# A change to a kernel

A Trainium2 kernel in raw Bass. Each change is traced through the code before it is run; then its result is given, and at the end why.

## The inputs

From the reference program:

~~~python
kernel_name = 'mk_recurrent_d2_jaxref_r8_273d60'
~~~

The reference program's inputs, by name, type and shape:

~~~text
L0_attn_x: float32 [2, 1024, 128]
L0_attn_w_qkv: float32 [128, 3072]
L0_attn_b_qkv: float32 [3072]
L0_attn_w_out: float32 [1024, 128]
L0_attn_b_out: float32 [128]
L0_ffn_router_w: float32 [128, 16]
L0_ffn_router_bias: float32 [16]
L0_ffn_expert_gate_w: float32 [15, 128, 64]
L0_ffn_expert_up_w: float32 [15, 128, 64]
L0_ffn_expert_down_w: float32 [15, 64, 128]
L0_ffn_conv_w: float32 [64, 128, 3]
L0_ffn_shared_up_w: float32 [128, 64]
L0_ffn_shared_down_w: float32 [64, 128]
L1_attn_gamma: float32 [128]
L1_attn_w_qkv: float32 [128, 3072]
L1_attn_w_out: float32 [1024, 128]
L1_ffn_w1_w: float32 [512, 128]
L1_ffn_w1_s: float32 [512]
L1_ffn_w2_w: float32 [512, 128]
L1_ffn_w2_s: float32 [512]
L1_ffn_h1_w: float32 [512, 512]
L1_ffn_h1_s: float32 [512]
L1_ffn_h2_w: float32 [512, 512]
L1_ffn_h2_s: float32 [512]
L1_ffn_w3_w: float32 [128, 512]
L1_ffn_w3_s: float32 [128]
~~~

## The kernel

This version passes the check below. Parts that the changes do not touch are left out, as marked.

~~~python
import math
from contextlib import ExitStack
import concourse.bass as bass
from concourse import mybir
F32 = mybir.dt.float32
F32R = mybir.dt.float32r
ACT = mybir.ActivationFunctionType
ALU = mybir.AluOpType
AX_X = mybir.AxisListType.X
P = 128
SEQS, LEN = 2, 1024
TOKENS = SEQS * LEN
CH = 512
CHUNKS = TOKENS // CH
HALVES = LEN // CH
HEADS, HD = 16, 64
PAIRS = HEADS // 2
STEPS = SEQS * PAIRS
KT = LEN // P
TT = CH // P
EXPERTS = 16
# ... lines 22 to 26 left out
HEAD_W = {"wo": (PAIRS, P), "bq": (2, PAIRS), "bk": (HEADS,), "bv": (HEADS,), "pos": (LEN,), "mask_h": (P,)}
# ... lines 28 to 33 left out
LO = 32
KB = 1024
W_QK = 2 * P
W_V = W_QK + P
class Place:
    def __init__(self, nc, ctx, tag=""):
        self.nc, self.ctx, self.tag = nc, ctx, tag
    def sb(self, name, shape, dt=F32):
        return self.ctx.enter_context(self.nc.sbuf_tensor(self.tag + name, shape, dt))
    def ps(self, name, shape):
        return self.ctx.enter_context(self.nc.psum_tensor(self.tag + name, shape, F32))
    def sem(self, name):
        return self.ctx.enter_context(self.nc.semaphore(self.tag + name))
# ... lines 47 to 49 left out
class Region:
    def __init__(self, nc, start, tag=""):
        self.nc, self.at, self.tag = nc, -(-start // 32) * 32, tag
    def sb(self, name, shape, dt=F32):
        t = self.nc.alloc_sbuf_tensor_at(self.tag + name, shape, dt, offset=self.at)
        self.at += -(-4 * math.prod(shape[1:]) // 32) * 32
        return t
class Const:
    pass
def tile(t):
    return slice(t * P, t * P + P)
def load_head(act, a, w, s_mask, s_bias):
    act.dma_start(w.mask_h[:, :], a["mask"].rearrange("(t h) n -> h t n", h=HEADS)).then_inc(s_mask, 16)
    for s in range(SEQS):
        rows = slice(HD * s, HD * s + HD)
        act.dma_start(w.bk[rows, :], a["bkv0"][0:HD, :]).then_inc(s_bias, 16)
        act.dma_start(w.pos[rows, :], a["pos"][0:HD, :]).then_inc(s_bias, 16)
    for s in range(SEQS):
        rows = slice(HD * s, HD * s + HD)
        for odd in range(2):
            of = slice(HD * odd, HD * odd + HD)
            act.dma_start(w.bq[rows, odd, :], a["bq0"][of, :]).then_inc(s_bias, 16)
BIASES = 4 * SEQS + SEQS
def first_norm(nc, c, a, x, xn, eps, weights_t, moe_raw, moe_w, sel_raw, sel, w, room, at, bank,
# ... lines 74 to 94 left out
    centred, squares = ([room.sb(f"{n}{i}", [P, CH]) for i in range(2)] for n in ("cen", "sq"))
    norm, inverse = (room.sb(n, [P, 2, TT]) for n in ("norm", "inv"))
    s_x = [at.sem(f"s_x{i}") for i in range(CHUNKS)]
    s_ident, s_cols, s_wq, s_wkv, s_wo, s_mask, s_bias, s_l, s_raw = (
        at.sem(n) for n in ("s_ident", "s_cols", "s_wq", "s_wkv", "s_wo0", "s_mask0", "s_bias", "s_l", "s_raw"))
    s_fill, s_mean, s_cen, s_sq, s_var, s_sd, s_rs, s_spread, s_cur = (
        at.sem(n + "0") for n in ("s_fill", "s_mean", "s_cen", "s_sq", "s_var", "s_sd", "s_rs", "s_spread", "s_cur"))
    s_logits, s_lg, s_whi, s_parts, s_route, s_rex, s_turn, s_wt, s_pad = (
        at.sem(n) for n in ("s_logits", "s_lg", "s_whi0", "s_parts", "s_route", "s_rex", "s_turn", "s_wt", "s_pad"))
# ... lines 104 to 106 left out
    PARTS = len(SPLIT)
    ROUTE = {n: i + 1 for i, n in enumerate(("sh0", "sh", "sm", "rsm", "pr", "m8", "m8b", "rep", "two", "two_eps",
                                             "rtwo", "mask", "wt", "cw", "hi", "lo"))}
    MEAN, VAR, SPREAD, LOGITS, TURNED = {0: 2, 1: 3}, 2, {3: 2, 4: 3}, 5, {10: 0, 11: 1, 12: 2, 13: 3}
    def part(t, i):
        size = t.shape[1] // PARTS
        return t[:, i * size:(i + 1) * size]
# ... lines 114 to 117 left out
    def sync(sp):
        for i in ORDER[0:2]:
            sp.dma_start(x[:, i, :], a["x"][:, i * CH:i * CH + CH]).then_inc(s_x[i], 16)
# ... lines 121 to 125 left out
        for i in ORDER[2:]:
            sp.dma_start(x[:, i, :], a["x"][:, i * CH:i * CH + CH]).then_inc(s_x[i], 16)
# ... lines 128 to 156 left out
    def tensor(pe, i):
# ... lines 158 to 170 left out
        elif i in SPREAD:
# ... lines 172 to 181 left out
        else:
            pe.wait_ge(s_route, ROUTE["lo"])
# ... lines 184 to 192 left out
        elif i in SPREAD:
# ... lines 194 to 196 left out
        elif i in TURNED:
# ... lines 198 to 210 left out
    def scalar(act, i):
        if i in MEAN:
            scalar_square(act, MEAN[i])
        elif i == VAR:
            act.wait_ge(s_var, CHUNKS)
            act.activation(norm[:, :, :].rearrange("r p t -> r (p t)"), bank[0][:, 0:2 * TT], ACT.Sqrt, bias=eps[:, :])\
               .then_inc(s_sd, 1)
        elif i == LOGITS + 1:
            act.wait_ge(s_route, ROUTE["sh"])
            act.activation(ex[:, :, :], ex[:, :, :], ACT.Exp).then_inc(s_rex, 1)
        elif i in TURNED:
            k = TURNED[i]
            act.wait_ge(s_turn, k + 1)
            act.activation(weights_t[:, k, :], bank[0], ACT.Copy).then_inc(s_wt, 1)
    def vector_centre(dve, p):
# ... lines 226 to 228 left out
        dve.tensor_tensor(centred[p % 2][:, :], x[:, ORDER[p], :], bank[p if p < 2 else 0], ALU.subtract).then_inc(s_cen, 1)
# ... lines 230 to 247 left out
        elif i in SPREAD:
# ... lines 249 to 254 left out
    def vector(dve, i):
        if i == LOGITS + 1:
# ... lines 257 to 259 left out
            dve.tensor_tensor(ex[:, :, :], lg[:, :, :], wide(top), ALU.subtract).then_inc(s_route, 1)
# ... lines 261 to 290 left out
        elif i == LOGITS + 5:
# ... lines 292 to 296 left out
            dve.wait_ge(s_route, ROUTE["hi"])
            dve.tensor_tensor(cm[:, :, LO:LO + EXPERTS].bitcast(F32R), cw[:, :, :], cm[:, :, E], ALU.subtract)\
# ... lines 299 to 309 left out
    def gpsimd(pool, i):
        if i == 0:
            pool.wait_ge(s_cur, 2)
            pool.tensor_copy(xn[:, 1:CHUNKS:HALVES, 0:HALO], xn[:, 0:CHUNKS:HALVES, CH:CH + HALO])
        if i not in SPLIT:
            return
        j = SPLIT.index(i)
        if j == 0:
            pool.wait_ge(s_raw, 16 * (len(moe_raw) + 1))
        pool.tensor_copy(part(sel, j), part(sel_raw, j))
        for n, (hi, _) in moe_w.items():
            d = pool.tensor_copy(part(hi, j), part(moe_raw[n], j))
        d.then_inc(s_whi, 1)
        pool.wait_ge(s_whi, j + 1)
        for n, (hi, lo) in moe_w.items():
            d = pool.tensor_tensor(part(lo, j), part(moe_raw[n], j), part(hi, j).bitcast(F32), ALU.subtract)
# ... lines 326 to 333 left out
def head_attention(nc, c, xn, w, f, room, at, banks, s_oc):
    s = Const()
    BLK = 128
    BLOCKS = LEN // BLK
    GROUPS, G = 8, 8
    TURN = GROUPS * G
    TURNS = LEN // TURN
    UNIT = 4
    QU = HEADS // UNIT
    UNITS = 3 * QU
    s.TURNS = TURNS
# ... lines 345 to 362 left out
    s_same = at.sem("s_same")
    s_pj, s_qk, s_vo, s_kb = (at.sem(n) for n in ("s_pj", "s_qk", "s_vo", "s_kb"))
    s_score, s_mul, s_red, s_vt, s_vtc, s_wide, s_o = (
        at.sem(n) for n in ("s_score", "s_mul", "s_red", "s_vt", "s_vtc", "s_wide", "s_o"))
    s_top, s_sub, s_ex, s_sum, s_rec, s_prob, s_pt, s_ptc, s_y, s_yc = (
        at.sem(n) for n in ("s_top", "s_sub", "s_ex", "s_sum", "s_rec", "s_prob", "s_pt", "s_ptc", "s_y", "s_yc"))
    def rows(seq):
        return slice(HD * seq, HD * seq + HD)
# ... lines 371 to 374 left out
    FIRST, EACH = 2 * QU, UNITS // 2
    def units(i, of):
        all_units = [divmod(FIRST + i * EACH + u, UNITS) for u in of]
        return [(b, u) for b, u in all_units if b < BLOCKS]
    def tensor_project(pe, b, u):
# ... lines 380 to 392 left out
        for j in range(UNIT):
# ... lines 394 to 400 left out
            for seq in range(SEQS):
                at_token = HALO + b % TT * BLK
                mm = pe.matmul(pj_ps[n % 2][rows(seq), j, :], lhs,
                               xn[:, seq * HALVES + b // TT, at_token:at_token + BLK],
                               start=True, stop=True, skip_group_check=True)
        mm.then_inc(s_pj, 1)
    def tensor_scores(pe, i, half):
# ... lines 408 to 415 left out
        for g in range(GROUPS // 2):
            of = i % 2 * GROUPS + half * GROUPS // 2 + g
            for seq in range(SEQS):
                mm = pe.matmul(s_ps[half][:, seq, tile(g)], q[i // 2 % 2][rows(seq), of, :, :],
                               k[i // 2 % 2][rows(seq), :, of * G:of * G + G], start=True, stop=True)
# ... lines 421 to 429 left out
    def tensor_turn(pe, n):
        pe.wait_ge(s_prob, n + 1)
        pe.wait_ge(s_mul, 2 * min(n + 2, TURNS))
        if n == TURNS - 1:
            pe.wait_ge(s_ptc, n)
        for seq in range(SEQS):
            mm = pe.transpose(p_ps[:, tile(seq)], prob[n % 2][:, seq, :, :], c.ident[:, :])
        mm.then_inc(s_pt, 1)
    def tensor_out(pe, n, r, part):
        if part == 0:
# ... lines 440 to 447 left out
        for t in (2 * part, 2 * part + 1):
            for seq in range(SEQS):
                for odd in range(2):
                    mm = pe.matmul(o_ps[r][rows(odd), t, seq, :], vt[n % 2][:, r * G // 2 + t, rows(seq)],
                                   wide[r][:, seq, t, PAIRS * odd:PAIRS * odd + PAIRS, :],
                                   start=True, stop=True, skip_group_check=True)
        if part:
# ... lines 455 to 462 left out
    def tensor_begin(pe):
        for u in range(FIRST):
# ... lines 465 to 519 left out
    def vector_begin(dve):
        dve.wait_ge(f.s_bias, 16 * BIASES)
        for u in range(FIRST):
# ... lines 523 to 547 left out
    def vector_last(dve):
        n = TURNS - 1
        dve.wait_ge(s_top, n + 1)
        dve.tensor_tensor(ex[n % 2][:, :, :, :], sc[n % 2][:, :, :, :], over_heads(top[n % 2]), ALU.subtract)\
# ... lines 552 to 572 left out
    def scalar_out(act, n, r):
# ... lines 574 to 576 left out
        act.activation(o[:, r * G // 2:r * G // 2 + G // 2, :, :, :].rearrange("r t s p g -> r (t s p g)"),
                       o_ps[r][:, :, :, :].rearrange("r t s n -> r (t s n)"), ACT.Copy).then_inc(s_oc, 1)
    def scalar_values(act, i, half):
# ... lines 580 to 582 left out
        act.activation(vt[i % 2][:, half * G // 2:half * G // 2 + G // 2, :].rearrange("r t n -> r (t n)"), x_ps[half],
                       ACT.Copy).then_inc(s_vtc, 1)
# ... lines 585 to 587 left out
    def scalar_turned(act, n):
        if n >= 1:
            act.wait_ge(s_wide, 2 * n)
        act.wait_ge(s_pt, n + 1)
        act.activation(pt[:, :, :, :].rearrange("r s h t -> r (s h t)"), p_ps, ACT.Copy).then_inc(s_ptc, 1)
    def scalar_y(act, n):
        act.wait_ge(s_y, n + 1)
        tokens = c.y[:, :].rearrange("r (s b o g t) -> r s b o g t", s=SEQS, t=G, g=GROUPS, o=BLK // TURN)
        act.activation(tokens[:, :, n // 2, n % 2, :, :].rearrange("r s g t -> r t s g"),
                       y_ps.rearrange("r s n -> r (s n)").rearrange("r (t s g) -> r t s g", s=SEQS, t=G),
                       ACT.Copy).then_inc(s_yc, 1)
    def scalar(act, i):
        if i == 0:
            act.wait_ge(f.s_bias, 16 * BIASES)
        if i >= 1:
            scalar_exp(act, i - 1)
        for b, u in units(i, (0, 1, 2, 3)):
            scalar_project(act, b, u)
        if i >= 2:
            scalar_out(act, i - 2, 0)
        for b, u in units(i, (4, 5)):
            scalar_project(act, b, u)
        if i >= 2:
            scalar_out(act, i - 2, 1)
        scalar_values(act, i, 0)
        scalar_values(act, i, 1)
        if i >= 1:
            scalar_turned(act, i - 1)
        if i >= 2:
            scalar_y(act, i - 2)
        f.scalar(act, i)
# ... lines 619 to 639 left out
    def gpsimd(pool, i):
        n = i - 1
        if 0 <= n:
            pool.wait_ge(s_top, n + 1)
            pool.tensor_tensor(ex[n % 2][:, :, :, :], sc[n % 2][:, :, :, :], over_heads(top[n % 2]), ALU.subtract)\
# ... lines 645 to 666 left out
def experts(nc, c, f, head, x, xn, xr, xr_hi, xr_lo, eps, weights_t, moe_w, sel, at, only, keep):
    s = Const()
    banks = at.banks(*((n, [P, CH]) for n in ("g_ps0", "u_ps0", "g_ps1", "u_ps1", "w_ps0", "w_ps1", "y_ps", "n_ps")))
    g_ps, u_ps, w_ps = ([banks[i][:, :] for i in of] for of in ((0, 2), (1, 3), (4, 5)))
    y_ps, n_ps = (t[:, :] for t in banks[6:])
    x_hi, x_lo = ([only.sb(f"xm_{part}{i}", [P, HALO + CH], F32R) for i in range(2)] for part in ("hi", "lo"))
    sg, su = ([only.sb(f"{n}{i}", [P, CH]) for i in range(2)] for n in ("sg", "su"))
    RING = 4
    h = [only.sb(f"h{i}", [P, CH]) for i in range(RING)]
    h_hi, h_lo = ([only.sb(f"h{i}{part}", [P, CH], F32R) for i in range(RING)] for part in ("hi", "lo"))
    gcol = keep.sb("gcol", [P, 1])
    own, gate, res, new = (keep.sb(n, [P, CH]) for n in ("own", "gate", "res", "new"))
    centred, squares, rsquares = (keep.sb(n, [P, CH]) for n in ("n1cen", "n1sq", "r1sq"))
    norm, inverse, rnorm, rclip, rinverse = (keep.sb(n, [P, TT]) for n in ("n1norm", "n1inv", "r1norm", "r1clip", "r1inv"))
    s_g, s_u, s_w, s_sg, s_su, s_h, s_hhi, s_hlo, s_y = (
        at.sem(n) for n in ("s_g", "s_u", "s_w", "s_sg", "s_su", "s_h", "s_hhi", "s_hlo", "s_y"))
    s_xhi, s_xlo, s_w8, s_own, s_sum, s_gate, s_gated, s_new = (
        at.sem(n) for n in ("s_xhi", "s_xlo", "s_w8", "s_own", "s_sum", "s_gate", "s_gated", "s_new"))
    s_mean, s_cen, s_sq, s_var, s_sd, s_rs, s_spread, s_xn = (
        at.sem(n) for n in ("s_mean", "s_cen", "s_sq", "s_var", "s_sd", "s_rs", "s_spread", "s_xn"))
    s_rsq, s_rvar, s_rsd, s_rclip, s_rrs, s_rspread, s_xr, s_xrhi, s_xrlo = (
        at.sem(n) for n in ("s_rsq", "s_rvar", "s_rsd", "s_rclip", "s_rrs", "s_rspread", "s_xr", "s_xrhi", "s_xrlo"))
    s_gcol = at.sem("s_gcol")
# ... lines 690 to 699 left out
    now = slice(HALO, HALO + CH)
    def tensor_norm(pe, kn, name):
        if name == "mean":
            if kn == 0:
                pe.wait_ge(head.s_yc, head.TURNS)
# ... lines 705 to 730 left out
    def scalar_norm(act, kn, name):
# ... lines 732 to 746 left out
        elif name == "xr_hi":
            act.wait_ge(s_xr, kn + 1)
            act.activation(xr_hi[:, kn, :], xr[:, kn, :], ACT.Copy).then_inc(s_xrhi, 1)
    def vector_norm(dve, kn, name):
# ... lines 751 to 754 left out
        elif name == "gated":
            dve.wait_ge(s_gate, kn + 1)
            dve.scalar_tensor_tensor(out=new[:, :], in0=c.y[:, kn * CH:kn * CH + CH], scalar=c.cols[:, 0:1],
# ... lines 758 to 761 left out
        elif name == "cen":
            dve.wait_ge(s_mean, kn + 1)
            dve.tensor_tensor(centred[:, :], x[:, kn, :], n_ps, ALU.subtract).then_inc(s_cen, 1)
# ... lines 765 to 781 left out
        elif name == "xr_lo":
            dve.wait_ge(s_xrhi, kn + 1)
            dve.tensor_tensor(xr_lo[:, kn, :], xr[:, kn, :], xr_hi[:, kn, :].bitcast(F32), ALU.subtract)\
               .then_inc(s_xrlo, 1)
    def tensor_gates(pe, n):
        def product(to, w, e, k, cut, first, last):
            hi, lo = hi_lo(w, e)
            pe.matmul(to, hi, x_hi[k % 2][:, cut], start=first, stop=False)
            pe.matmul(to, lo, x_hi[k % 2][:, cut], start=False, stop=False)
            return pe.matmul(to, hi, x_lo[k % 2][:, cut], start=False, stop=last)
# ... lines 792 to 796 left out
        if n == 1:
            pe.wait_ge(head.s_vtc, 2 * head.TURNS)
        if n >= 2:
            pe.wait_ge(s_sg, n - 1)
        mm = product(g_ps[n % 2], "wg", e, k, now, True, e < EPAIRS - 1)
        if e == EPAIRS - 1:
            product(g_ps[n % 2], "wc", 0, k, slice(0, CH), False, False)
            mm = product(g_ps[n % 2], "wc", 1, k, slice(1, 1 + CH), False, True)
# ... lines 805 to 808 left out
    def tensor_weights(pe, n):
# ... lines 810 to 812 left out
        if n == 1:
            pe.wait_ge(head.s_ptc, head.TURNS)
# ... lines 815 to 817 left out
    def tensor(pe, n):
# ... lines 819 to 823 left out
        if 0 <= t < ALL:
            k_y, e_y = t // EPAIRS, t % EPAIRS
            if t == 0:
                pe.wait_ge(head.s_oc, 2 * head.TURNS - 1)
# ... lines 828 to 830 left out
            hi, lo = hi_lo("wd", e_y)
            r = t % RING
            pe.matmul(y_ps, hi, h_hi[r][:, :], start=e_y == 0, stop=False)
            pe.matmul(y_ps, lo, h_hi[r][:, :], start=False, stop=False)
            pe.matmul(y_ps, hi, h_lo[r][:, :], start=False, stop=e_y == EPAIRS - 1).then_inc(s_y, 1)
# ... lines 836 to 841 left out
    def scalar_x(act):
        act.activation(x_hi[0][:, :], xn[:, 0, :], ACT.Copy).then_inc(s_xhi, 1)
    def scalar(act, n):
        k, e = n // EPAIRS, n % EPAIRS
        if n < ALL:
            if n >= 2:
                act.wait_ge(s_su, n - 1)
            act.wait_ge(s_g, n + 1)
            act.activation(sg[n % 2][:, :], g_ps[n % 2], ACT.Silu).then_inc(s_sg, 1)
        t = n - 1
        if 0 <= t < ALL:
            r = t % RING
            if t >= RING:
                act.wait_ge(s_y, t - RING + 1)
            act.wait_ge(s_h, t + 1)
            act.activation(h_hi[r][:, :], h[r][:, :], ACT.Copy).then_inc(s_hhi, 1)
        if e == 2 and k + 1 < CHUNKS:
            if k >= 1:
                act.wait_ge(s_u, k * EPAIRS)
            act.activation(x_hi[(k + 1) % 2][:, :], xn[:, k + 1, :], ACT.Copy).then_inc(s_xhi, 1)
        kn, names = norms(n)
        for name in names:
            scalar_norm(act, kn, name)
    def vector_x(dve):
        dve.wait_ge(s_xhi, 1)
        dve.tensor_tensor(x_lo[0][:, :], xn[:, 0, :], x_hi[0][:, :].bitcast(F32), ALU.subtract).then_inc(s_xlo, 1)
# ... lines 868 to 888 left out
    def gpsimd(pool, n):
        k, e = n // EPAIRS, n % EPAIRS
        t = n - 1
        if 0 <= t < ALL:
# ... lines 893 to 896 left out
            pool.tensor_tensor(h_lo[r][:, :], h[r][:, :], h_hi[r][:, :].bitcast(F32), ALU.subtract).then_inc(s_hlo, 1)
        if e == 2 and k + 1 < CHUNKS:
            pool.wait_ge(s_xhi, k + 2)
            pool.tensor_tensor(x_lo[(k + 1) % 2][:, :], xn[:, k + 1, :], x_hi[(k + 1) % 2][:, :].bitcast(F32),
                               ALU.subtract).then_inc(s_xlo, 1)
# ... lines 902 to 906 left out
    s.s_cen, s.s_sd, s.s_xn, s.s_rsd, s.s_xr, s.s_xrlo = s_cen, s_sd, s_xn, s_rsd, s_xr, s_xrlo
    return s
def second_attention(nc, c, head, e, a, xr, xr_hi, xr_lo, early, pairs, late, at):
    s = Const()
    w_raw = early.sb("w_raw", [P, PAIRS, W_V])
    wo = early.sb("wo", [P, PAIRS, P])
    diag = early.sb("diag_all", [P, LEN])
    q_max = early.sb("q_max", [P, LEN], F32R)
    minus = early.sb("minus", [P, P], F32R)
# ... lines 916 to 923 stand in the diff
    acc = late.sb("acc", [P, HALVES, 2, CH])
    o_sum, rden, o_n = (late.sb(n, [P, HALVES, CH]) for n in ("o_sum", "rden", "o_n"))
    st_ps, mx_ps, o_ps, pj_ps = at.banks(("st_ps", [P, 2, 2, CH]), ("mx_ps", [P, 2, CH]), ("o_ps", [P, CH]),
                                         ("pj_ps", [P, CH]))
    s_fill, s_rowfill, s_w, s_wo, s_whi, s_wlo = (
        at.sem(n) for n in ("s_fill", "s_rowfill", "s_w1", "s_wo", "s_whi1", "s_wlo"))
    s_pj, s_first = at.sem("s_pj"), at.sem("s_first")
    s_st, s_exp, s_acc, s_pv = (at.sem(n) for n in ("s_st", "s_exp", "s_acc", "s_pv"))
# ... lines 932 to 937 stand in the diff
    INVERT = {(6, 0): (0, 0, 0), (6, 1): (0, 1, 0), (0, 0): (0, 2, -1), (1, 0): (0, 3, -1),
              (2, 0): (1, 0, -1), (2, 1): (1, 1, -1), (4, 0): (1, 2, -1), (4, 1): (1, 3, -1)}
    QK = (("qk", 0, 0), ("qk", 1, 0), ("qk", 1, 1), ("qk", 0, 1))
    BEFORE = (QK[0], QK[1], QK[2], ("tr", 1), QK[3], ("v", 0), ("out", 1), ("tr", 0))
    AFTER = {1: ("den", 1), 2: ("out", 0), 5: ("den", 0), 6: ("v", 1)}
    AHEAD = {**{u: 1 for u in QK}, ("v", 0): 1, ("v", 1): 1, ("tr", 0): 1, ("tr", 1): 0, ("den", 0): 0,
             ("den", 1): -1, ("out", 0): -1, ("out", 1): -1}
    MX = [(i, keys) for first in (0, TT) for keys in range(2) for i in range(first, first + TT)]
    LAST = CHUNKS - 1
# ... lines 947 to 949 left out
    def before(m, b):
        q = m + AHEAD[BEFORE[b]]
        return (q, BEFORE[b]) if 0 <= q < STEPS else None
    def after(m, b):
# ... lines 954 to 956 left out
        return (q, AFTER[b]) if 0 <= q < STEPS else None
    def norm_at(m, b):
        return [(LAST, ("norm", n)) for n in NORMS_AT.get((m, b), ()) if n in ("mean", "var", "spread", "rvar", "rspread")]
    turns = [(0, QK[2]), (0, QK[3]), (0, ("v", 0)), (0, ("v", 1)), (0, ("tr", 0))]
    turns += [u for m in range(STEPS + 1) for b in range(BATCHES)
# ... lines 962 to 964 left out
    def maximum(m, b, second):
        n = 2 * (BATCHES * (m + 1) + b - 3) + second
        return (n // 16, n % 16) if 0 <= n < 16 * STEPS else None
    def half_of(half):
        return slice(half * CH, half * CH + CH)
    def rows(h):
        return slice(HD * h, HD * h + HD)
    def chunk(q, half):
        return q // PAIRS * HALVES + half
    def sync(sp):
        sp.wait_ge(head.s_yc, head.TURNS)
# ... lines 976 to 982 left out
    def bank_free(pe, turn):
# ... lines 984 to 987 left out
        if u[0] == "qk":
            pe.wait_ge(s_lo, 4 * q + QK.index(u) + 1)
# ... lines 990 to 1007 left out
    def tensor_unit(pe, q, u):
        p = q % PAIRS
        to = pj_ps[:, :]
        if (q, u) == (0, QK[0]):
            pe.wait_ge(e.s_sg, e.ALL - 1)
            to = st_ps[:, 0, 0, :]
        elif (q, u) == (0, QK[1]):
# ... lines 1015 to 1018 left out
        if u[0] == "qk":
            _, t, half = u
            if u == QK[0] and q < PAIRS:
                pe.wait_ge(s_wlo, q + 1)
            if u == QK[0] and q % PAIRS == 0:
                pe.wait_ge(e.s_xrlo, chunk(q, 1) + 1)
            hi, lo = xr_hi[:, chunk(q, half), :], xr_lo[:, chunk(q, half), :]
            pe.matmul(to, w_hi[:, p, tile(t)], hi, start=True, stop=False)
            pe.matmul(to, w_hi[:, p, tile(t)], lo, start=False, stop=False)
            mm = pe.matmul(to, w_lo[:, p, tile(t)], hi, start=False, stop=True)
        elif u[0] == "v":
            for i in range(TT):
                for h in range(2):
                    mm = pe.matmul(pj_ps[rows(h), tile(i)], xr[:, chunk(q, u[1]), i * P + h * HD:i * P + h * HD + HD],
                                   w_raw[:, p, W_QK:W_V], start=True, stop=True, skip_group_check=True)
        elif u[0] == "tr":
            pe.wait_ge(s_row, 2 * q + u[1] + 1)
            for h in range(2):
                mm = pe.matmul(pj_ps[rows(h), 0:P], mx_row[:, h, :], c.ident[:, :], start=True, stop=True,
                               skip_group_check=True)
        elif u[0] == "den":
            half = u[1]
            pe.wait_ge(s_acc, ADDS * q + 7 * (half + 1))
            for h in range(2):
                mm = pe.matmul(pj_ps[rows(h), :], c.ones[:, 0:HD], acc[:, half, h, :],
                               start=True, stop=True, skip_group_check=True)
        else:
# ... lines 1046 to 1049 left out
            for h in range(2):
                mm = pe.matmul(pj_ps[rows(h), :], wo[:, p, rows(h)], o_n[:, half, :], start=True, stop=True,
                               skip_group_check=True)
        mm.then_inc(s_first if q == 0 and u in QK[:2] else s_pj, 1)
    def maxima_banks(q, n):
        return st_ps[:, 2 - n % 3, :, :] if q == 0 and n < 8 and n % 3 else mx_ps[:, :, :]
    def tensor_maxima(pe, q, n):
        i, keys = MX[n]
        if n in (0, 4, 8):
            pe.wait_ge(s_hi, 4 * q + {0: 2, 4: 3, 8: 4}[n])
        if q == 0 and n < 3:
# ... lines 1061 to 1063 left out
            elif n == 2:
                pe.wait_ge(s_lo, 2)
        elif q == 0 and n < 8:
            pe.wait_ge(s_mxr, n - 2)
        else:
            pe.wait_ge(s_mxr, 16 * q + n)
        to = maxima_banks(q, n)
        for h in range(2):
            mm = pe.matmul(to[:, h, :], q_hi[q % 2][rows(h), tile(i)], k_hi[q % 2][rows(h), half_of(keys)],
                           start=True, stop=True)
        mm.then_inc(s_mx, 1)
    def tensor_scores(pe, m, slot):
# ... lines 1076 to 1093 stand in the diff
        if slot == 0:
            pe.wait_ge(s_v, 2 * m + 2)
        if j == 0:
            if m or half:
                pe.wait_ge(s_osum, 2 * m + half)
            else:
                pe.wait_ge(e.s_sum, CHUNKS)
        pe.wait_ge(s_exp, 16 * m + slot + 1)
        for h in range(2):
            mm = pe.matmul(o_ps[rows(h), :], v_cur[:, m % 2, j, rows(h)], prob[:, (16 * m + slot) % RING, h, :],
                           start=(j == 0), stop=(j == KT - 1), skip_group_check=True)
        mm.then_inc(s_pv, 1)
    def tensor_begin(pe):
        tensor_unit(pe, 0, QK[0])
        tensor_unit(pe, 0, QK[1])
        e.tensor(pe, e.ALL)
        tensor_unit(pe, 0, QK[2])
# ... lines 1111 to 1114 left out
        tensor_unit(pe, 0, QK[3])
# ... lines 1116 to 1124 left out
    def tensor(pe, m, b):
# ... lines 1126 to 1128 left out
        if m < STEPS:
# ... lines 1130 to 1138 left out
        if 0 <= last < 16 * STEPS:
# ... lines 1140 to 1146 left out
    def scalar_split(act, p):
        act.wait_ge(s_w, 16 * PAIRS)
        act.activation(w_hi[:, p, :], w_raw[:, p, 0:W_QK], ACT.Copy).then_inc(s_whi, 1)
    def qk_bank(q, u):
        return st_ps[:, 0, u[1], :] if q == 0 and u in QK[:2] else pj_ps[:, :]
    def scalar_unit(act, q, u):
        if u[0] == "qk":
            _, t, half = u
            if u == QK[0] and q >= 2:
                act.wait_ge(s_st, 16 * (q - 1))
            if q == 0 and u in QK[:2]:
                act.wait_ge(s_first, t + 1)
# ... lines 1159 to 1164 stand in the diff
            act.wait_ge(s_pj, count_of[q, u])
            act.activation(v_cur[:, q % 2, TT * u[1]:TT * u[1] + TT, :],
                           pj_ps[:, :].rearrange("p (t n) -> p t n", t=TT), ACT.Copy).then_inc(s_v, 1)
        elif u[0] == "den":
            half = u[1]
            if q:
# ... lines 1171 to 1176 stand in the diff
        act.wait_ge(s_pv, 16 * q + KT * (half + 1))
        act.activation(o_sum[:, half, :], o_ps[:, :], ACT.Copy).then_inc(s_osum, 1)
    def scalar_begin(act):
        scalar_unit(act, 0, QK[0])
        scalar_unit(act, 0, QK[1])
# ... lines 1182 to 1187 stand in the diff
        scalar_unit(act, 0, ("v", 1))
    def scalar(act, m, b):
        if m < STEPS:
            for slot in (2 * b, 2 * b + 1):
                n = 16 * m + slot
                act.wait_ge(s_st, n + 1)
                if n >= RING:
                    old = n - RING
                    act.wait_ge(s_pv, old + 1)
                    act.wait_ge(s_acc, ADDS * (old // 16) + 7 * (old % 16 // KT) + max(1, old % KT))
                act.activation(prob[:, n % RING, :, :], st_ps[:, slot % 2, :, :], ACT.Exp, scale=SCALE).then_inc(s_exp, 1)
        for name in NORMS_AT.get((m, b), ()):
# ... lines 1200 to 1205 stand in the diff
            scalar_keep(act, m - 1, 1)
        if after(m, b):
            scalar_unit(act, *after(m, b))
    def vector_start(dve):
        dve.wait_ge(head.s_yc, head.TURNS)
        dve.memset(mx_row[:, :, :], 0.0).then_inc(s_rowfill, 1)
        dve.memset(mx_part[:, :, :, :], 0.0).then_inc(s_rowfill, 1)
    def vector_split(dve, p):
        dve.wait_ge(s_whi, p + 1)
# ... lines 1215 to 1223 stand in the diff
        dve.tensor_tensor(q_max[:, half_of(half)].rearrange("p (i n) -> p i n", i=TT),
                          pj_ps[:, 0:P].unsqueeze(1).to_broadcast([P, TT, P]),
                          diag[:, half_of(half)].rearrange("p (i n) -> p i n", i=TT), ALU.mult).then_inc(s_max, 1)
    def vector_add_out(dve, q, u):
        half = u[1]
        if q % PAIRS:
            dve.wait_ge(s_out, 2 * (q - 1) + half + 1)
        dve.wait_ge(s_pj, count_of[q, u])
        y = c.y[:, q // PAIRS * LEN + half * CH:q // PAIRS * LEN + half * CH + CH]
# ... lines 1233 to 1245 left out
    def vector_invert(dve, m, b, place):
        if (b, place) not in INVERT:
            return
        half, n, ahead = INVERT[b, place]
        q = m + ahead
        if not 0 <= q < STEPS:
# ... lines 1252 to 1254 left out
        part = rden[:, half, tile(n)]
        dve.reciprocal(part, part).then_inc(s_rcp, 1)
# ... lines 1257 to 1261 left out
        dve.tensor_tensor(o_n[:, half, :], o_sum[:, half, :], rden[:, half, :], ALU.mult).then_inc(s_on, 1)
    def vector_begin(dve):
        vector_low(dve, 0, QK[0])
        vector_low(dve, 0, QK[1])
        dve.wait_ge(s_rowfill, 2)
        vector_maxima(dve, 0, 0)
        vector_maxima(dve, 0, 1)
        vector_low(dve, 0, QK[2])
        vector_maxima(dve, 0, 2)
# ... lines 1271 to 1276 stand in the diff
        vector_spread_max(dve, 0, ("tr", 0))
        vector_maxima(dve, 0, 8)
        vector_maxima(dve, 0, 9)
    def vector(dve, m, b):
        first, second = maximum(m, b, 0), maximum(m, b, 1)
        if first:
            vector_maxima(dve, *first)
        vector_invert(dve, m, b, 0)
        if b and after(m, b - 1) and AFTER[b - 1][0] == "out":
            vector_add_out(dve, *after(m, b - 1))
        for name in NORMS_AT.get((m, b), ()):
            e.vector_norm(dve, LAST, name)
        at_b = before(m, b)
        if at_b and at_b[1][0] == "tr":
            vector_spread_max(dve, *at_b)
        if second:
            vector_maxima(dve, *second)
        if at_b and at_b[1][0] == "qk":
            vector_low(dve, *at_b)
# ... lines 1296 to 1301 stand in the diff
            vector_normalize(dve, m - 1, 1)
    def gpsimd_start(pool):
        pool.wait_ge(head.s_yc, head.TURNS)
        pool.memset(diag[:, :], 0.0).then_inc(s_fill, 1)
        pool.memset(minus[:, :].bitcast(F32), -1.0).then_inc(s_fill, 1)
    def gpsimd(pool, m, slot):
        half, j = slot // KT, slot % KT
        if j == 0:
            return
# ... lines 1311 to 1327 left out
    s.V_END, s.V_HALF = count_of[STEPS - 1, ("v", 1)], count_of[PAIRS - 1, ("v", 1)]
    s.ADDS_END = ADDS * STEPS
    return s
def last_network(nc, c, e, t2, a, x, xn, out, raw, at, token_places, weight_place, pair_place, raw_place, late_place):
# ... lines 1332 to 1337 left out
    x_hi, x_lo = (pair_place.sb(n, [P, CH], F32R) for n in ("x_hi", "x_lo"))
    RING = 3
    whole = [late_place.sb(f"whole{i}", [P, CH]) for i in range(RING)]
    act_hi, act_lo = ([[place.sb(f"act{i}{m}{part}", [P, CH], F32R) for m in range(HT)]
                       for i, place in enumerate((first, late_place, late_place))]
                      for part, first in (("hi", pair_place), ("lo", raw_place)))
    sg = [raw_place.sb(f"sgm{i}", [P, CH]) for i in range(2)]
    gate, res, fin = (late_place.sb(n, [P, CH]) for n in ("gate_m", "res_m", "fin"))
    BANKS = 7
    bank = at.banks(*((f"bank{i}", [P, CH]) for i in range(BANKS + 1)))
    s_raw, s_hi_w, s_lo_w = at.sem("s_raw2"), at.sem("s_hi_w"), at.sem("s_lo_w")
    s_full = [at.sem(f"s_full{i}") for i in range(BANKS)]
    s_sg, s_t, s_a, s_hi, s_hi_a, s_lo = (at.sem(n) for n in ("s_sgm", "s_t", "s_a", "s_him", "s_hi_a", "s_lom"))
    s_xhi, s_xlo, s_last, s_gate, s_mul, s_fin, s_store = (
        at.sem(n) for n in ("s_xhim", "s_xlom", "s_last", "s_gatem", "s_mul", "s_fin", "s_store"))
# ... lines 1353 to 1357 left out
    def use(k, layer, m, second=0):
# ... lines 1359 to 1373 left out
    def sync_out(sp):
        for k in range(CHUNKS):
            sp.wait_ge(s_fin, k + 1)
            sp.dma_start(out[:, k * CH:k * CH + CH], fin[:, :]).then_inc(s_store, 16)
        sp.wait_ge(s_store, 16 * CHUNKS)
    def product(pe, to, n, t, cut, hi, lo, first, last):
        pe.matmul(to[:, :], w_hi[n][t][:, cut], hi[:, :], start=first, stop=False)
        pe.matmul(to[:, :], w_lo[n][:, t, cut], hi[:, :], start=False, stop=False)
        return pe.matmul(to[:, :], w_hi[n][t][:, cut], lo[:, :], start=False, stop=last)
    def bank_free(pe, b, n):
        if n == 0:
            if b < 4:
                pe.wait_ge(t2.s_exp, 16 * STEPS)
            elif b < 6:
                pe.wait_ge(t2.s_mxr, 16 * STEPS)
            else:
                pe.wait_ge(t2.s_osum, 2 * STEPS)
# ... lines 1391 to 1407 left out
    def tensor_hidden(pe, k, layer, m):
# ... lines 1409 to 1411 left out
        for j in range(HT):
            if k == 0 and m == 0 and j == 0:
                pe.wait_ge(s_lo_w, cut_by[w])
            if m == 0:
                pe.wait_ge(s_lo, whole_no(k, layer - 1, j) + 1)
            mm = product(pe, bank[b], w, j, tile(m), act_hi[layer - 1][j], act_lo[layer - 1][j], j == 0, j == HT - 1)
        mm.then_inc(s_full[b], 1)
    def tensor_last(pe, k):
        for j in range(HT):
            if j == 0:
                if k == 0:
                    pe.wait_ge(s_lo_w, cut_by["m3"])
                    pe.wait_ge(t2.s_out, 2 * STEPS)
                else:
                    pe.wait_ge(s_gate, k)
            pe.wait_ge(s_lo, whole_no(k, 2, j) + 1)
            mm = product(pe, bank[BANKS], "m3", j, slice(0, P), act_hi[2][j], act_lo[2][j], j == 0, j == HT - 1)
        mm.then_inc(s_last, 1)
    def scalar_split(act, i):
# ... lines 1431 to 1436 left out
        act.activation(w_hi[n][t][:, :], raw[n][:, t, :], ACT.Copy).then_inc(s_hi_w, 1)
    def gpsimd_split(pool, i):
        n, t = tiles[i]
        pool.wait_ge(s_hi_w, i + 1)
        pool.tensor_tensor(w_lo[n][:, t, :], raw[n][:, t, :], w_hi[n][t][:, :].bitcast(F32), ALU.subtract).then_inc(s_lo_w, 1)
    def scalar_cut(act, k, m):
# ... lines 1443 to 1446 left out
        act.activation(act_hi[0][m][:, :], whole[whole_no(k, 0, m) % RING][:, :], ACT.Copy).then_inc(s_hi, 1)
# ... lines 1448 to 1457 left out
    def scalar_hidden(act, k, layer, m):
        b, n = use(k, layer, m)
        w_no = whole_no(k, layer, m)
        act.wait_ge(s_lo, w_no - RING + 1)
        act.wait_ge(s_full[b], n + 1)
        act.activation(whole[w_no % RING][:, :], bank[b][:, :], ACT.Gelu, scale=col(1 + layer, m)).then_inc(s_a, 1)
# ... lines 1464 to 1468 left out
    def vector_x(dve, k):
        if k == 0:
            dve.wait_ge(t2.s_pj, t2.V_END)
            dve.wait_ge(t2.s_st, 16 * (STEPS - 1))
# ... lines 1473 to 1477 left out
        dve.tensor_tensor(x_lo[:, :], xn[:, k, HALO:], x_hi[:, :].bitcast(F32), ALU.subtract).then_inc(s_xlo, 1)
    def vector_cut(dve, k, m):
        dve.wait_ge(s_hi, k * HT + m + 1)
        dve.tensor_tensor(act_lo[0][m][:, :], whole[whole_no(k, 0, m) % RING][:, :], act_hi[0][m][:, :].bitcast(F32),
                          ALU.subtract).then_inc(s_lo, 1)
    def vector_first(dve, k, m):
        b, n = use(k, 0, m, 1)
        w_no = whole_no(k, 0, m)
        if w_no >= RING:
            dve.wait_ge(s_lo, w_no - RING + 1)
        else:
            dve.wait_ge(t2.s_st, 16 * STEPS)
        dve.wait_ge(s_full[b], n + 1)
        dve.wait_ge(s_sg, k * HT + m + 1)
        dve.scalar_tensor_tensor(out=whole[w_no % RING][:, :], in0=bank[b][:, :], scalar=col(1, m), in1=sg[m % 2][:, :],
# ... lines 1493 to 1497 left out
    def vector_hidden(dve, k, layer, m):
        w_no = whole_no(k, layer, m)
        if m == 0 and layer == 1:
# ... lines 1501 to 1503 left out
            else:
                dve.wait_ge(t2.s_pv, 16 * STEPS)
# ... lines 1506 to 1509 left out
        hi = act_hi[layer][m]
        dve.tensor_copy(hi[:, :], whole[w_no % RING][:, :]).then_inc(s_hi_a, 1)
        dve.wait_ge(s_hi_a, k * 2 * HT + (layer - 1) * HT + m + 1)
        dve.tensor_tensor(act_lo[layer][m][:, :], whole[w_no % RING][:, :], hi[:, :].bitcast(F32), ALU.subtract)\
           .then_inc(s_lo, 1)
    def vector_last(dve, k):
# ... lines 1516 to 1518 left out
        dve.tensor_tensor(res[:, :], c.y[:, k * CH:k * CH + CH], gate[:, :], ALU.mult).then_inc(s_mul, 1)
# ... lines 1520 to 1530 left out
def two_layers(nc, a, out):
    with ExitStack() as ctx:
        at = Place(nc, ctx)
# ... lines 1534 to 1539 left out
        x = at.sb("x", [P, CHUNKS, CH])
        xn = at.sb("xn", [P, CHUNKS, HALO + CH])
        eps = at.sb("eps", [P, 1])
        XR = nc.sbuf_base
        xr = at.sb("xr", [P, CHUNKS, CH])
        xr_hi, xr_lo = (at.sb(n, [P, CHUNKS, CH], F32R) for n in ("xr_hi", "xr_lo"))
        room = Region(nc, XR)
        w = Const()
        w.wq, w.wkv = room.sb("head_wq", [P, HEADS, HD]), room.sb("head_wkv", [P, HEADS, P])
        FIRST = nc.sbuf_base
        room = Region(nc, FIRST)
        weights_t = room.sb("weights_t", [CW, CHUNKS, CH], F32R)
        moe_w, moe_raw = {}, {}
        for n, size in MOE_W.items():
            hi, start = room.sb(f"{n}_hi", [P, size], F32R), room.at
            moe_w[n] = hi, room.sb(f"{n}_lo", [P, size], F32R)
            moe_raw[n] = Region(nc, start).sb(f"{n}_raw", [P, size])
        start = room.at
        sel = room.sb("sel", [CW, (EPAIRS + 1) * P], F32R)
        sel_raw = Region(nc, start).sb("sel_raw", [CW, (EPAIRS + 1) * P])
        HEAD = room.at
        room = Region(nc, HEAD, "ha_")
        banks, = at.banks(("ha_banks", [P, 8, CH]))
        s_oc = at.sem("ha_s_oc")
        first = first_norm(nc, c, a, x, xn, eps, weights_t, moe_raw, moe_w, sel_raw, sel, w, room, at,
                           [banks[:, n, :] for n in (6, 7)], s_oc)
        head = head_attention(nc, c, xn, w, first, room, Place(nc, ctx, "ha_"), banks, s_oc)
        w.wo, w.bq, w.bk, w.bv, w.pos, w.mask_h = (room.sb("head_" + n, [P, *size]) for n, size in HEAD_W.items())
# ... lines 1568 to 1574 stand in the diff
        behind = Region(nc, late.at)
        raw = {n: behind.sb(f"{n}_w", [P, of, size]) for n, (of, size) in MLP_W.items()}
# ... lines 1577 to 1583 stand in the diff
        END = STEPS - 1
        def split_at(m, b):
            if m == END:
                return end.EARLY + b
            return m - PAIRS if b == 4 and 0 <= m - PAIRS < end.EARLY else None
        with nc.Block() as block:
            @block.sync
            def _(sp):
                first.sync(sp)
                t2.sync(sp)
                end.sync_raw(sp)
                end.sync_out(sp)
            @block.tensor
            def _(pe):
                first.tensor_begin(pe)
                head.tensor_begin(pe)
                for i in range(TURNS):
# ... lines 1601 to 1608 stand in the diff
                head.tensor_outs(pe, TURNS - 1, 0)
                head.tensor_outs(pe, TURNS - 1, 1)
                e.tensor(pe, 2)
                head.tensor_y(pe, TURNS - 1)
                for n in range(3, e.ALL):
                    e.tensor(pe, n)
                t2.tensor_begin(pe)
                for m in range(STEPS):
                    for b in range(BATCHES):
                        t2.tensor(pe, m, b)
                t2.tensor(pe, STEPS, 0)
                end.tensor_first(pe, 0, 0)
                end.tensor_first(pe, 0, 1)
                t2.tensor(pe, STEPS, 1)
                end.tensor_first(pe, 0, 2)
                t2.tensor(pe, STEPS, 2)
# ... lines 1625 to 1627 left out
                t2.tensor(pe, STEPS, 6)
# ... lines 1629 to 1634 left out
                        for m in range(HT):
                            if (k, layer) != (0, 1) or m >= 2:
                                end.tensor_hidden(pe, k, layer, m)
                end.tensor_last(pe, CHUNKS - 1)
            @block.scalar
            def _(act):
                first.scalar_begin(act)
                for i in range(TURNS - 1):
                    head.scalar(act, i)
# ... lines 1644 to 1655 stand in the diff
                head.scalar_y(act, TURNS - 1)
                for n in range(3, e.ALL):
                    e.scalar(act, n)
                    if SPLIT <= n < SPLIT + PAIRS:
                        t2.scalar_split(act, n - SPLIT)
                t2.scalar_begin(act)
                for m in range(STEPS):
                    for b in range(BATCHES):
                        t2.scalar(act, m, b)
                        if split_at(m, b) is not None:
                            end.scalar_split(act, split_at(m, b))
                t2.scalar(act, STEPS, 0)
                end.scalar_first(act, 0, 0)
                end.scalar_first(act, 0, 1)
                t2.scalar(act, STEPS, 1)
# ... lines 1671 to 1682 left out
            def _(dve):
# ... lines 1684 to 1687 left out
                for i in range(TURNS - 1):
                    head.vector(dve, i)
                e.vector_x(dve)
                head.vector(dve, TURNS - 1)
# ... lines 1692 to 1699 left out
                for m in range(STEPS):
# ... lines 1701 to 1703 left out
                t2.vector(dve, STEPS, 0)
                end.vector_first(dve, 0, 0)
                t2.vector(dve, STEPS, 1)
                end.vector_first(dve, 0, 1)
                t2.vector(dve, STEPS, 2)
                end.vector_first(dve, 0, 2)
                t2.vector(dve, STEPS, 3)
                t2.vector(dve, STEPS, 4)
                t2.vector(dve, STEPS, 5)
                end.vector_first(dve, 0, 3)
                t2.vector(dve, STEPS, 6)
# ... lines 1715 to 1726 left out
            def _(pool):
                first.gpsimd_begin(pool)
                head.gpsimd_begin(pool)
                for i in range(TURNS):
                    head.gpsimd(pool, i)
                for n in (TURNS - 2, TURNS - 1):
# ... lines 1733 to 1738 left out
                for m in range(STEPS):
# ... lines 1740 to 1743 left out
def kernel(**inputs):
# ... lines 1745 to 1778 left out
    for n in ("w1", "w2", "h1", "h2"):
        cols.append(i[f"L1_ffn_{n}_s"].reshape(HT, P).T)
# ... lines 1781 to 1789 left out
    for e in range(EXPERTS):
        rows = [e, LO + e] if e < EXPERTS - 1 else [EXPERTS]
        sel[rows, e // 2, (e % 2) * HD:(e % 2 + 1) * HD] = 1.0
# ... lines 1793 to 1795 left out
    angle = np.arange(LEN, dtype=f)[:, None] * steps
    pos = np.zeros((LEN, HD), f)
    pos[:, 0::2], pos[:, 1::2] = np.sin(angle), np.cos(angle)
    a["pos"] = np.zeros((P, LEN), f)
# ... lines 1800 to 1811 left out
    return r.results[0]["out"].T.reshape(SEQS, LEN, P)
~~~

## The check

Each version is built for the chip and then run in the instruction-level simulator with its race detector on. The run must end, and the outputs must be finite and agree with the reference within bounds. A version can fail by a data race, a semaphore race, a deadlock, NaN or inf, wrong values, a read of memory that it has not written, or a refusal by the build. The simulator fills memory that was never written with NaN and refuses most reads of bytes that still belong to an earlier tile.

## Change 1, to the kernel above

~~~diff
--- before.py
+++ after.py
@@ -916,8 +916,14 @@
     mx_part = early.sb("mx_part", [P, 2, KT, 2])
     mx_row = early.sb("mx_row", [P, 2, HD])
     w_hi, w_lo = (pairs.sb(n, [P, PAIRS, W_QK], F32R) for n in ("w_hi", "w_lo"))
-    q_hi, q_lo, k_hi, k_lo = ([place.sb(n, [P, LEN], F32R) for place in (pairs, late)]
-                              for n in ("q_hi", "q_lo", "k_hi", "k_lo"))
+    TWO = 2 * P
+    q_hi, q_lo, k_hi, d_hi = ([place.sb(n, [P, size], F32R) for place in (pairs, late)]
+                              for n, size in (("q_hi", LEN), ("q_lo", LEN), ("k_hi", LEN), ("d_hi", LEN - TWO)))
+    d_all, d_lo = [], []
+    for place in (pairs, late):
+        d_all.append(Region(nc, place.at).sb("d_all", [P, LEN]))
+        d_lo.append(place.sb("d_lo", [P, LEN], F32R))
+    k_all = early.sb("k_all", [P, LEN - TWO])
     v_cur = late.sb("v_cur", [P, 2, KT, P])
     RING = 6
     prob = late.sb("prob", [P, RING, 2, CH])
@@ -932,6 +938,7 @@
     s_mx, s_mxr, s_row, s_max = (at.sem(n) for n in ("s_mx", "s_mxr", "s_row", "s_max"))
     s_hi, s_lo, s_v, s_den, s_osum, s_rcp, s_on, s_out = (
         at.sem(n) for n in ("s_hi", "s_lo", "s_v", "s_den", "s_osum", "s_rcp", "s_on", "s_out"))
+    s_kall, s_dhi, s_dlo = (at.sem(n) for n in ("s_kall", "s_dhi", "s_dlo"))
     BATCHES = 8
     ADDS = 14
     RCPS = 4
@@ -1076,18 +1083,26 @@
         half, j = slot // KT, slot % KT
         if j == 0:
             pe.wait_ge(s_max, 2 * m + half + 1)
+            if half == 0:
+                pe.wait_ge(s_dlo, m + 1)
         if m or slot >= 2:
             pe.wait_ge(s_exp, 16 * m + slot - 1)
         st = st_ps[:, slot % 2, :, :]
-        qh, ql, kh, kl = (t[m % 2] for t in (q_hi, q_lo, k_hi, k_lo))
+        qh, ql, kh, dh, dl = (t[m % 2] for t in (q_hi, q_lo, k_hi, d_hi, d_lo))
+        fresh = j < 2
+        if fresh:
+            for h in range(2):
+                pe.matmul(st[:, h, :], minus[rows(h), :], q_max[rows(h), half_of(half)], start=True, stop=False)
+        upper = kh[:, tile(j)] if fresh else dh[:, tile(j - 2)]
         for h in range(2):
-            pe.matmul(st[:, h, :], kh[rows(h), tile(j)], qh[rows(h), half_of(half)], start=True, stop=False)
+            pe.matmul(st[:, h, :], upper[rows(h), :], qh[rows(h), half_of(half)], start=False, stop=False,
+                      skip_group_check=True)
         for h in range(2):
-            pe.matmul(st[:, h, :], kh[rows(h), tile(j)], ql[rows(h), half_of(half)], start=False, stop=False)
+            pe.matmul(st[:, h, :], upper[rows(h), :], ql[rows(h), half_of(half)], start=False, stop=False,
+                      skip_group_check=True)
         for h in range(2):
-            pe.matmul(st[:, h, :], kl[rows(h), tile(j)], qh[rows(h), half_of(half)], start=False, stop=False)
-        for h in range(2):
-            mm = pe.matmul(st[:, h, :], minus[rows(h), :], q_max[rows(h), half_of(half)], start=False, stop=True)
+            mm = pe.matmul(st[:, h, :], dl[rows(h), tile(j)], qh[rows(h), half_of(half)], start=False, stop=True,
+                           skip_group_check=True)
         mm.then_inc(s_st, 1)
     def tensor_outputs(pe, m, slot):
         half, j = slot // KT, slot % KT
@@ -1159,6 +1174,12 @@
             else:
                 act.wait_ge(s_pj, count_of[q, u])
             act.activation((k_hi if t else q_hi)[q % 2][:, half_of(half)], qk_bank(q, u), ACT.Copy).then_inc(s_hi, 1)
+            if t:
+                if q and half == 0:
+                    act.wait_ge(s_lo, 4 * (q - 1) + 3)
+                size = TWO if half else CH
+                act.activation(k_all[:, half * CH:half * CH + size], qk_bank(q, u)[:, 0:size], ACT.Copy)\
+                   .then_inc(s_kall, 1)
         elif u[0] == "v":
             if u[1] == 0 and q >= 2:
                 act.wait_ge(s_pv, 16 * (q - 1))
@@ -1171,6 +1192,9 @@
                 act.wait_ge(s_on, 2 * (q - 1) + half + 1)
             act.wait_ge(s_pj, count_of[q, u])
             act.activation(rden[:, half, :], pj_ps[:, :], ACT.Copy).then_inc(s_den, 1)
+    def scalar_differences(act, q):
+        act.wait_ge(s_lo, 4 * q + 3)
+        act.activation(d_hi[q % 2][:, :], d_all[q % 2][:, TWO:], ACT.Copy).then_inc(s_dhi, 1)
     def scalar_keep(act, q, half):
         if q:
             act.wait_ge(s_on, 2 * (q - 1) + half + 1)
@@ -1182,6 +1206,7 @@
         e.scalar(act, e.ALL)
         scalar_unit(act, 0, QK[2])
         scalar_unit(act, 0, QK[3])
+        scalar_differences(act, 0)
         e.scalar_norm(act, LAST, "gate")
         act.wait_ge(e.s_y, e.ALL)
         scalar_unit(act, 0, ("v", 0))
@@ -1200,6 +1225,8 @@
             e.scalar_norm(act, LAST, name)
         if before(m, b):
             scalar_unit(act, *before(m, b))
+        if b == 3 and m + 1 < STEPS:
+            scalar_differences(act, m + 1)
         if b == 4 and m < STEPS:
             scalar_keep(act, m, 0)
         if b == 0 and m >= 1:
@@ -1215,9 +1242,22 @@
         dve.tensor_tensor(w_lo[:, p, :], w_raw[:, p, 0:W_QK], w_hi[:, p, :].bitcast(F32), ALU.subtract).then_inc(s_wlo, 1)
     def vector_low(dve, q, u):
         _, t, half = u
+        whole = qk_bank(q, u)
         dve.wait_ge(s_hi, 4 * q + QK.index(u) + 1)
-        hi, lo = (part[q % 2][:, half_of(half)] for part in ((k_hi, k_lo) if t else (q_hi, q_lo)))
-        dve.tensor_tensor(lo, qk_bank(q, u), hi.bitcast(F32), ALU.subtract).then_inc(s_lo, 1)
+        if t == 0:
+            dve.tensor_tensor(q_lo[q % 2][:, half_of(half)], whole, q_hi[q % 2][:, half_of(half)].bitcast(F32),
+                              ALU.subtract).then_inc(s_lo, 1)
+        elif half == 0:
+            dve.tensor_tensor(d_lo[q % 2][:, 0:TWO], whole[:, 0:TWO], k_hi[q % 2][:, 0:TWO].bitcast(F32), ALU.subtract)
+            dve.wait_ge(s_kall, 2 * q + 1)
+            dve.tensor_tensor(d_all[q % 2][:, TWO:CH], whole[:, TWO:], k_all[:, 0:TWO], ALU.subtract).then_inc(s_lo, 1)
+        else:
+            dve.wait_ge(s_kall, 2 * q + 2)
+            dve.tensor_tensor(d_all[q % 2][:, CH:], whole, k_all[:, TWO:], ALU.subtract).then_inc(s_lo, 1)
+    def vector_differences(dve, q):
+        dve.wait_ge(s_dhi, q + 1)
+        dve.tensor_tensor(d_lo[q % 2][:, TWO:], d_all[q % 2][:, TWO:], d_hi[q % 2][:, :].bitcast(F32), ALU.subtract)\
+           .then_inc(s_dlo, 1)
     def vector_spread_max(dve, q, u):
         half = u[1]
         dve.wait_ge(s_pj, count_of[q, u])
@@ -1271,6 +1311,7 @@
         vector_maxima(dve, 0, 3)
         e.vector_norm(dve, LAST, "sum")
         vector_low(dve, 0, QK[3])
+        vector_differences(dve, 0)
         for n in range(4, 8):
             vector_maxima(dve, 0, n)
         dve.wait_ge(s_wo, 16 * (2 + PAIRS))
@@ -1296,6 +1337,8 @@
         if at_b and at_b[1][0] == "out":
             vector_add_out(dve, *at_b)
         vector_invert(dve, m, b, 1)
+        if b == 3 and m + 1 < STEPS:
+            vector_differences(dve, m + 1)
         if b == 1 and m >= 1:
             vector_normalize(dve, m - 1, 0)
         if b == 5 and m >= 1:
@@ -1568,7 +1611,7 @@
         only = Region(nc, HEAD)
         keep = Region(nc, HEAD + 41 * KB)
         pairs = Region(nc, HEAD + 56 * KB)
-        early = Region(nc, HEAD + 90 * KB)
+        early = Region(nc, HEAD + 91 * KB)
         late = Region(nc, FIRST)
         e = experts(nc, c, first, head, x, xn, xr, xr_hi, xr_lo, eps, weights_t, moe_w, sel, at, only, keep)
         t2 = second_attention(nc, c, head, e, a, xr, xr_hi, xr_lo, early, pairs, late, at)
@@ -1577,7 +1620,7 @@
         WEIGHTS = late.at
         token_places = [[Region(nc, XR + 8 * KB * i + 4 * KB * half) for half in range(2)] for i in range(3)]
         end = last_network(nc, c, e, t2, a, x, xn, out, raw, at, token_places, Region(nc, WEIGHTS), Region(nc, HEAD + 56 * KB),
-                           Region(nc, HEAD + 90 * KB), Region(nc, FIRST))
+                           Region(nc, HEAD + 91 * KB), Region(nc, FIRST))
         BATCHES, TURNS = t2.BATCHES, head.TURNS
         STARTED = 4
         SPLIT = 8
@@ -1601,8 +1644,8 @@
                     head.tensor(pe, i)
                 e.tensor(pe, 0)
                 head.tensor_outs(pe, TURNS - 2, 0)
+                head.tensor_turn(pe, TURNS - 1)
                 head.tensor_outs(pe, TURNS - 2, 1)
-                head.tensor_turn(pe, TURNS - 1)
                 e.tensor_gates(pe, 1)
                 head.tensor_y(pe, TURNS - 2)
                 e.tensor_weights(pe, 1)
@@ -1644,12 +1687,12 @@
                 e.scalar_x(act)
                 head.scalar(act, TURNS - 1)
                 head.scalar_exp(act, TURNS - 1)
+                e.scalar(act, 0)
                 head.scalar_out(act, TURNS - 2, 0)
-                e.scalar(act, 0)
+                head.scalar_turned(act, TURNS - 1)
                 head.scalar_out(act, TURNS - 2, 1)
-                head.scalar_turned(act, TURNS - 1)
+                e.scalar(act, 1)
                 head.scalar_y(act, TURNS - 2)
-                e.scalar(act, 1)
                 head.scalar_out(act, TURNS - 1, 0)
                 head.scalar_out(act, TURNS - 1, 1)
                 e.scalar(act, 2)
~~~

### Trace

1. The hunks in order.
- Allocation: `k_lo` goes. `d_hi` [P,768], `d_lo` [P,1024] with `d_all` over the same bytes, and `k_all` [P,768] in `early` are added.
- Semaphores `s_kall`, `s_dhi`, `s_dlo` are added.
- `tensor_scores`: the `minus` product moves first and runs only for `j < 2`. Later tiles add differences onto the standing bank.
- `scalar_unit`: a second copy from the projection bank into `k_all`.
- `scalar_differences` is new, called in `scalar_begin` and at `b == 3`.
- `vector_low` is split, `vector_differences` is new, with calls likewise.
- `early` and the last network's raw place move from 90 to 91 KiB.
- On PE and ACT, the last head turn and the first expert calls are reordered.

2. Algebra of the scores. Slot parity equals `j % 2`, so j=2 uses the banks of j=0 and j=7 those of j=5. For j=0 the bank holds -max + k0·q. For j=2 `upper = dh[:, tile(0)]` and `dl[:, tile(2)]` give (k2-k0)·q, so the bank becomes -max + k2·q. For j=7 `dh[:, tile(5)]` and `dl[:, tile(7)]` carry k7-k5. At half 1, j=0 is slot 8, which is fresh again with `start=True`. The sum telescopes correctly.

3. Do the written bits hold? Each `st[:, h, :]` is 512 fp32, one whole bank, 128 partitions. The Trainium skill's PSUM page says `first_mm` clears a bank's bits, an unflagged matmul adds where they are set, and ScalarE reads or writes do not change them. The `minus` matmul sets all columns, so j=2, 4 and 6 add. The `stop=True` then `start=False` sequence carries `skip_group_check=True`. The other printed tenants, QK[0], QK[1] and `maxima_banks` with n<8, belong to q=0. The n=8 maxima use `mx_ps`. Later projections use `pj_ps`. Nothing printed writes the score banks between j=0 and j=7.

4. Is a bank added to while exp reads it? `pe.wait_ge(s_exp, 16 * m + slot - 1)` at slot 2 demands one exp, that of slot 0. At m=1, slot 0 it demands 15, the exp of slot 14. The same bank's reader is finished in each case.

5. Difference operands. Half 0: ACT fills `k_all[0:512]`, and DVE computes `d_all[256:512] = whole[256:] - k_all[0:256]`. Half 1: ACT fills `k_all[512:768]`, and DVE computes `d_all[512:1024] = whole - k_all[256:768]`. Sizes are 256 against 256 and 512 against 512. `d_hi` takes 768 columns from `d_all[256:]`. `d_lo[0:256]` takes the low part for fresh tiles. Every byte has a writer before `s_dlo`. The last DVE op overwrites `d_all` at identical addresses element by element, so it is an in-place subtract.

6. Counts. Step q emits `s_lo` four times, in order QK[0..3]. Both k halves are done at 4q+3, which `scalar_differences` awaits. `s_kall` rises by two per q, with waits 2q+1 and 2q+2. `s_dhi` and `s_dlo` rise once per q, and PE awaits m+1 at slot 0. For q=15, the calls at m=14, b=3 supply value 16. No step lacks its increment. The first DVE write of `d_lo[0:256]` has no increment, but DVE is a strict FIFO by the skill and later DVE ops carry `s_lo` and `s_dlo`. ACT's and DVE's later exchange also separates these ops.

7. Overwrites. `k_all` for q is guarded by `s_lo >= 4(q-1)+3`, the last reader of q-1. QK[0] for q≥2 waits `s_st >= 16(q-1)`, so q-2's scores have finished before `d_lo`, `d_all` and `d_hi` of that parity are rewritten. The DVE side inherits that through `s_hi`. `q_max` is now read less, and its writer follows the `tr` product on PE.

8. Does the extra ACT read of the projection bank escape the next PE write? DVE waits `s_kall` before the op that raises `s_lo`, so a consumer of `s_lo` also follows the ACT copy.

9. Do ACT and DVE read one bank together? In half 0 DVE's `whole[:, 0:TWO]` read waits only `s_hi`, while ACT may run the `k_all` copy from the same bank. Nothing orders these. The Trainium skill's PSUM page says read against read on one bank and quadrant is a collision on the chip. Both are reads, so no byte has a conflicting writer. Whether the detector reports such a pair is not settled by the code. This remains the open risk.

10. Deadlock in the start. DVE: low QK[3], then `vector_differences(0)` awaiting `s_dhi` 1. ACT: QK[3], then `scalar_differences(0)` awaiting `s_lo` 3, already raised by low QK[2]. In the loop at b=3, ACT awaits 4(m+1)+3 from DVE's b=2 and DVE awaits ACT's b=3. No cycle.

11. Space. `pairs`: 16 KiB for `w_hi` and `w_lo`, 12 for `q_hi`, `q_lo`, `k_hi`, 3 for `d_hi`, 4 for `d_lo`: 35 KiB, ending at HEAD+91 exactly, where `early` starts. `early`: 12288+4096+4096+4096+512+128+512+3072 = 28800 bytes. `late` grows 3 KiB, ahead of the raw weights. HEAD, `HALO` and `MLP_W` sizes are left out, so the totals cannot be formed. The last network's `whole` (6 KiB) still lies over `q_hi` and `q_lo` and waits all `s_st`. Its `act_lo[0]` and `sg` take 12 KiB and still lie over `w_raw`.

12. Reordering. PE's turn 15 needs `s_prob` 16, `s_mul` 32 and `s_ptc` 15. ACT gives `s_ptc` 15 within `head.scalar(15)`. `scalar_turned(15)` needs `s_wide` 30, which concerns turn 14 and not its second output product. `e.scalar(1)` needs gates 1, which PE issues after the turn and second outs, whose ACT partners now come before it. Both engines keep one order: out 0, turn, out 1, gates 1, y. The `s_h` 1 it needs comes from expert 0 on DVE, where the order is left out. `sg` and `h_hi` land in `only`, over head room, and most of those overlaid buffers are left out too.

13. Numerics. Differences are rounded in fp32 and split in two parts, and at most three are summed. The dropped low-by-low term is of the usual size, so finite and close values are expected.

14. Weighing. Data flow, counts and overwrites close. The riskiest new access is the accumulation onto a bank after its exp, closed by `pe.wait_ge(s_exp, 16 * m + slot - 1)`. What stays open is the read-read overlap of step 9, a possible bank conflict, and the hidden space total. The forecast is a pass with real doubt toward a bank conflict.

Verdict before the run: it passes the check (chance of passing: 63 in 100).

### Result

The version failed with a data race.

~~~text
PsumBankConflict: PSUM bank conflict (core 0): DVE READ(st_ps) and the earlier Activation READ(st_ps) both use PSUM bank 1, partitions 0-31, and nothing orders them: the earlier instruction is Activation instruction #358 and engine DVE is only synchronized with Activation instructions through #357.
Prior Instruction I-9042 : ACT Activation out=[dt.float32@k_all_177_set:[[768, 128], [1, 512]]] in=[dt.float32@st_ps_set+512:[[2048, 128], [1, 512]], 0, 1, 0] func=ActivationFunctionType.Copy  update:S[s_kall]++1
Current Instruction I-11601 : DVE TensorTensor wait:S[s_hi]>=2 out=[dt.float32r@d_lo_174_set:[[1024, 128], [1, 256]]] in=[dt.float32@st_ps_set+512:[[2048, 128], [1, 256]], dt.float32@k_hi_169_set:[[1024, 128], [1, 256]]] op=AluOpType.subtract 
~~~

## Why change 1 failed

Another version passed the same check. Against the failing version:

~~~diff
--- before.py
+++ after.py
@@ -1092,7 +1092,7 @@
         fresh = j < 2
         if fresh:
             for h in range(2):
-                pe.matmul(st[:, h, :], minus[rows(h), :], q_max[rows(h), half_of(half)], start=True, stop=False)
+                pe.matmul(st[:, h, :], minus[rows(h), :], q_max[rows(h), half_of(half)], start=True, stop=True)
         upper = kh[:, tile(j)] if fresh else dh[:, tile(j - 2)]
         for h in range(2):
             pe.matmul(st[:, h, :], upper[rows(h), :], qh[rows(h), half_of(half)], start=False, stop=False,
@@ -1243,13 +1243,13 @@
     def vector_low(dve, q, u):
         _, t, half = u
         whole = qk_bank(q, u)
-        dve.wait_ge(s_hi, 4 * q + QK.index(u) + 1)
         if t == 0:
+            dve.wait_ge(s_hi, 4 * q + QK.index(u) + 1)
             dve.tensor_tensor(q_lo[q % 2][:, half_of(half)], whole, q_hi[q % 2][:, half_of(half)].bitcast(F32),
                               ALU.subtract).then_inc(s_lo, 1)
         elif half == 0:
+            dve.wait_ge(s_kall, 2 * q + 1)
             dve.tensor_tensor(d_lo[q % 2][:, 0:TWO], whole[:, 0:TWO], k_hi[q % 2][:, 0:TWO].bitcast(F32), ALU.subtract)
-            dve.wait_ge(s_kall, 2 * q + 1)
             dve.tensor_tensor(d_all[q % 2][:, TWO:CH], whole[:, TWO:], k_all[:, 0:TWO], ALU.subtract).then_inc(s_lo, 1)
         else:
             dve.wait_ge(s_kall, 2 * q + 2)
~~~

For `("qk", 1, 0)` ACT now reads the projection bank twice: the copy into `k_hi`, which raises `s_hi`, then the added copy into `k_all`, which raises `s_kall`. In the failing `vector_low`, DVE waits `s_hi >= 4 * q + QK.index(u) + 1` and at once reads `whole[:, 0:TWO]`. The wait `s_kall >= 2 * q + 1` stands only after that read.

At q=0, QK[1] has index 1, so the wait is `s_hi >= 2`, as the message prints. `qk_bank` gives `st_ps[:, 0, 1, :]`, element offset 512, which is PSUM bank 1. DVE is ordered behind ACT #357 (the `k_hi` copy by its `s_hi` wait, likely) and not behind #358, I-9042, which reads the same bank. The `half == 1` branch had its `s_kall` wait before its read.

The rule stands in the message and in the Trainium skill's PSUM page: two engines on one bank and quadrant collide, reads against reads included. The second hunk moves the `s_kall` wait ahead of both DVE reads. ACT is strict FIFO, so that wait also covers the `k_hi` copy. This cures the fault. The `stop=True` edit in the first hunk does not bear on it, since it does not order DVE's read after ACT's.

A chip would be harmed if the reads overlap: error 1004 and mostly wrong data for colliding readers, by the same page (not run).

The trace in hindsight. Step 9 found the exact pair and quoted the collision rule, then set it aside: "Both are reads, so no byte has a conflicting writer." It left open whether the detector reports such a pair, although the cited page includes reads against reads. Nothing printed orders the two, so the fault holds by rule and step 14 should have ranked it as the failure.

Step 8 is true, but the ordering it gives protects the next PE write, and it says nothing of DVE's first read in the `half == 0` branch.

Step 6 says ACT's and DVE's later exchange separates the first `d_lo` write from what follows; that exchange orders SBUF consumers and comes too late for the bank read. Step 4 is correct: `s_exp >= 1` at m=0, slot 2 covers slot 0, and `s_exp >= 15` at m=1, slot 0 covers slot 14, the last reader of that bank pair.

To carry over. When a change adds a second read of a PSUM bank on one engine, check that every other engine's later access to that bank is ordered, directly or through another engine's wait, after the last read, not only the first. Treat an unordered read against read on one bank and quadrant as a conflict.
